# A change to a kernel

A Trainium2 kernel in Tile for eight cores. Each change is traced through the code before it is run; then its result is given, and at the end why.

## The reference

~~~python
import numpy as np
import jax
import jax.numpy as jnp
def _softmax(x, axis=-1):
    return jax.nn.softmax(x, axis=axis)
def _gelu(x):
    return jax.nn.gelu(x, approximate=True)
def _silu(x):
    return jax.nn.silu(x)
def _sigmoid(x):
    return jax.nn.sigmoid(x)
def _layernorm(x, axis=-1, eps=1e-05):
    m = jnp.mean(x, axis=axis, keepdims=True)
    v = jnp.var(x, axis=axis, keepdims=True)
    return (x - m) / jnp.sqrt(v + eps)
def _scatter_add(tgt, idx, src, axis=0):
    return tgt.at[idx].add(src)
def _segment_sum(src, seg, n):
    return jax.ops.segment_sum(src, seg, n)
kernel_name = 'mk_macaron_d1_jaxref_r4_5ff95c'
def setup_float32(seed: int=0):
    np.random.seed(seed)
    _w = jnp.asarray
    def _L0_attn_setup():
        import jax, jax.numpy as jnp
        import numpy as np
        CHUNK = 32
        key = jax.random.key(0)
        ks = jax.random.split(key, 7)
        B, T, D = (4, 2048, 256)
        s = 1.0 / np.sqrt(D)
        return {'x': jax.random.normal(ks[0], (B, T, D), jnp.float32), 'W_q': jax.random.normal(ks[1], (D, D), jnp.float32) * s, 'W_k': jax.random.normal(ks[2], (D, D), jnp.float32) * s, 'W_v': jax.random.normal(ks[3], (D, D), jnp.float32) * s, 'W_g': jax.random.normal(ks[4], (D, D), jnp.float32) * s, 'W_o': jax.random.normal(ks[5], (D, D), jnp.float32) * s, 'log_decay': jax.random.normal(ks[6], (D,), jnp.float32) * 0.1}
    _L0_attn_in = _L0_attn_setup()
    def _L0_ffn_setup():
        import jax, jax.numpy as jnp
        import numpy as np
        B, N, D = (4, 1024, 256)
        E, S, F = (16, 64, 512)
        DO = 256
        EPS = 1e-05
        def _layernorm(x, g, b):
            mu = jnp.mean(x, axis=-1, keepdims=True)
            var = jnp.mean(jnp.square(x - mu), axis=-1, keepdims=True)
            return (x - mu) * jax.lax.rsqrt(var + EPS) * g + b
        key = jax.random.key(0)
        ks = jax.random.split(key, 8)
        d = {'x': jax.random.normal(ks[0], (B, N, D), dtype=jnp.float32), 'norm_g': jnp.ones((D,), jnp.float32), 'norm_b': jnp.zeros((D,), jnp.float32), 'slot_g': jnp.ones((D,), jnp.float32), 'slot_b': jnp.zeros((D,), jnp.float32), 'scale': jnp.ones((1,), jnp.float32), 'slot_embeds': jax.random.normal(ks[1], (E, S, D), jnp.float32) / np.sqrt(D), 'Wg': jax.random.normal(ks[2], (E, D, F), jnp.float32) * np.sqrt(2.0 / (D + F)), 'bg': jnp.zeros((E, F), jnp.float32), 'Wu': jax.random.normal(ks[3], (E, D, F), jnp.float32) * np.sqrt(2.0 / (D + F)), 'bu': jnp.zeros((E, F), jnp.float32), 'Wd': jax.random.normal(ks[4], (E, F, DO), jnp.float32) * np.sqrt(2.0 / (F + DO)), 'bd': jnp.zeros((E, DO), jnp.float32)}
        return d
    _L0_ffn_in = _L0_ffn_setup()
    _d = {'L0_attn_x': _L0_attn_in['x'], 'L0_attn_W_q': _L0_attn_in['W_q'], 'L0_attn_W_k': _L0_attn_in['W_k'], 'L0_attn_W_v': _L0_attn_in['W_v'], 'L0_attn_W_g': _L0_attn_in['W_g'], 'L0_attn_W_o': _L0_attn_in['W_o'], 'L0_attn_log_decay': _L0_attn_in['log_decay'], 'L0_ffn_norm_g': _L0_ffn_in['norm_g'], 'L0_ffn_norm_b': _L0_ffn_in['norm_b'], 'L0_ffn_slot_g': _L0_ffn_in['slot_g'], 'L0_ffn_slot_b': _L0_ffn_in['slot_b'], 'L0_ffn_scale': _L0_ffn_in['scale'], 'L0_ffn_slot_embeds': _L0_ffn_in['slot_embeds'], 'L0_ffn_Wg': _L0_ffn_in['Wg'], 'L0_ffn_bg': _L0_ffn_in['bg'], 'L0_ffn_Wu': _L0_ffn_in['Wu'], 'L0_ffn_bu': _L0_ffn_in['bu'], 'L0_ffn_Wd': _L0_ffn_in['Wd'], 'L0_ffn_bd': _L0_ffn_in['bd']}
    _x0 = _d['L0_attn_x']
    _d['L0_attn_x'] = jax.random.normal(jax.random.fold_in(jax.random.key(0), 1), (4, 2048, 256), dtype=_x0.dtype)
    del _x0
    return _d
def reference_float32(L0_attn_x, L0_attn_W_q, L0_attn_W_k, L0_attn_W_v, L0_attn_W_g, L0_attn_W_o, L0_attn_log_decay, L0_ffn_norm_g, L0_ffn_norm_b, L0_ffn_slot_g, L0_ffn_slot_b, L0_ffn_scale, L0_ffn_slot_embeds, L0_ffn_Wg, L0_ffn_bg, L0_ffn_Wu, L0_ffn_bu, L0_ffn_Wd, L0_ffn_bd):
    def _L0_attn_ref(x, W_q, W_k, W_v, W_g, W_o, log_decay):
        import jax, jax.numpy as jnp
        import numpy as np
        CHUNK = 32
        B, T, D = x.shape
        C = CHUNK
        nc = T // C
        Q = x @ W_q.T
        K = x @ W_k.T
        V = x @ W_v.T
        decay = jax.lax.stop_gradient(jax.nn.sigmoid(log_decay[0]))
        pos = jnp.arange(C, dtype=x.dtype)
        diff = pos[:, None] - pos[None, :]
        mask = jnp.where(diff >= 0, decay ** diff, jnp.zeros((), x.dtype))
        Qc = Q.reshape(B, nc, C, D)
        Kc = K.reshape(B, nc, C, D)
        Vc = V.reshape(B, nc, C, D)
        S = jnp.einsum('bncd,bnkd->bnck', Qc, Kc) * mask
        O = jnp.einsum('bnck,bnkd->bncd', S, Vc).reshape(B, T, D)
        gate = jax.nn.sigmoid(x @ W_g.T)
        out = gate * O @ W_o.T + x
        return out
    def _L0_ffn_ref(x, norm_g, norm_b, slot_g, slot_b, scale, slot_embeds, Wg, bg, Wu, bu, Wd, bd):
        import jax, jax.numpy as jnp
        import numpy as np
        B, N, D = (4, 1024, 256)
        E, S, F = (16, 64, 512)
        DO = 256
        EPS = 1e-05
        def _layernorm(x, g, b):
            mu = jnp.mean(x, axis=-1, keepdims=True)
            var = jnp.mean(jnp.square(x - mu), axis=-1, keepdims=True)
            return (x - mu) * jax.lax.rsqrt(var + EPS) * g + b
        x = _layernorm(x, norm_g, norm_b)
        se = _layernorm(slot_embeds, slot_g, slot_b) * scale
        logits = jnp.einsum('bnd,esd->bnes', x, se)
        dispatch = jax.nn.softmax(logits, axis=1)
        combine = jax.nn.softmax(logits.reshape(x.shape[0], x.shape[1], -1), axis=-1)
        slots = jnp.einsum('bnd,bnes->besd', x, dispatch)
        gate = jax.nn.gelu(jnp.einsum('besd,edf->besf', slots, Wg) + bg[None, :, None, :], approximate=False)
        up = jnp.einsum('besd,edf->besf', slots, Wu) + bu[None, :, None, :]
        eout = jnp.einsum('besf,efo->beso', gate * up, Wd) + bd[None, :, None, :]
        eout = eout.reshape(eout.shape[0], -1, eout.shape[-1])
        return jnp.einsum('bns,bso->bno', combine, eout)
    x = L0_attn_x
    x = x + 0.5 * _L0_ffn_ref(_layernorm(x, axis=-1), L0_ffn_norm_g, L0_ffn_norm_b, L0_ffn_slot_g, L0_ffn_slot_b, L0_ffn_scale, L0_ffn_slot_embeds, L0_ffn_Wg, L0_ffn_bg, L0_ffn_Wu, L0_ffn_bu, L0_ffn_Wd, L0_ffn_bd)
    x = x + _L0_attn_ref(_layernorm(x, axis=-1), L0_attn_W_q, L0_attn_W_k, L0_attn_W_v, L0_attn_W_g, L0_attn_W_o, L0_attn_log_decay)
    x = x + 0.5 * _L0_ffn_ref(_layernorm(x, axis=-1), L0_ffn_norm_g, L0_ffn_norm_b, L0_ffn_slot_g, L0_ffn_slot_b, L0_ffn_scale, L0_ffn_slot_embeds, L0_ffn_Wg, L0_ffn_bg, L0_ffn_Wu, L0_ffn_bu, L0_ffn_Wd, L0_ffn_bd)
    return x
_drawn_inputs = setup_float32
def setup_float32(seed=0):
    import zlib
    import numpy as np
    out = dict(_drawn_inputs(seed))
    spreads = {'L0_ffn_norm_g': (1.0, 0.2),
     'L0_ffn_norm_b': (0.0, 0.1),
     'L0_ffn_slot_g': (1.0, 0.2),
     'L0_ffn_slot_b': (0.0, 0.1),
     'L0_ffn_bg': (0.0, 0.1),
     'L0_ffn_bu': (0.0, 0.1),
     'L0_ffn_bd': (0.0, 0.1)}
    factors = {}
    for name, (base, spread) in spreads.items():
        noise = np.random.default_rng([zlib.crc32(name.encode()), seed]).standard_normal(out[name].shape)
        drawn = base * np.exp(spread * noise) if base else spread * noise
        out[name] = jnp.asarray(drawn.astype(out[name].dtype))
    for name, factor in factors.items():
        out[name] = (out[name] * factor).astype(out[name].dtype)
    return out
def setup_inputs():
    return {k: jnp.asarray(v).astype(jnp.bfloat16) for k, v in setup_float32(0).items()}
def reference(**inputs):
    out = reference_float32(**{k: v.astype(jnp.float32) for k, v in inputs.items()})
    return jax.tree.map(lambda v: v.astype(jnp.bfloat16), out)
~~~

## The kernel

This version passes the check below. Parts that the changes do not touch are left out, as marked.

~~~python
import concourse.bass as bass
import numpy as np
from contextlib import contextmanager
import concourse.tile as tile
from concourse import mybir
from concourse.libnrt import get_dma_mask_from_physical, logical_to_physical_core_id
from concourse.libnrt import PhysicalAddress
ACT = mybir.ActivationFunctionType
OP = mybir.AluOpType
AX = mybir.AxisListType
F32 = mybir.dt.float32
BF = mybir.dt.bfloat16
ENG = mybir.EngineType
D = 256
NT = 8
EPS = 1e-5
HOP = 0.16
LOOK = 0.1
NCH = 8
def input_shard_spec():
    ab = ("core_a", "core_b")
    return {
        "L0_attn_x": (ab, "hbm", None),
        "L0_ffn_Wg": ("hbm", None, None),
        "L0_ffn_Wu": ("hbm", None, None),
        "L0_ffn_Wd": ("hbm", None, None),
        "L0_ffn_bg": ("hbm", None),
        "L0_ffn_bu": ("hbm", None),
        "L0_ffn_bd": ("hbm", None),
    }
def _peer(arm, rank):
    base = arm.logical - arm.logical % 8
    phys = logical_to_physical_core_id(base + rank, arm.node_id_4)
    pa = PhysicalAddress.from_phys(phys)
    mask = get_dma_mask_from_physical(arm.pa.phys, phys)
    return dict(pid=pa.pnc, routing_id=pa.rid, dma_engine_mask=mask)
class _Op:
    __slots__ = ("eng", "fn", "dur", "lat", "deps", "idx", "start", "end", "prio", "succ", "nb")
def _is_ap(v):
    return hasattr(v, "tensor") and hasattr(v, "ap") and hasattr(v, "offset")
# ... lines 41 to 49 left out
    idx = np.zeros(1, dtype=np.int64)
    for st, n in dims[1:]:
        idx = (idx[:, None] + st * np.arange(n)[None, :]).reshape(-1)
    idx = np.unique(idx + off) * sz // 2
    if sz == 4:
        idx = np.concatenate([idx, idx + 1])
    return ap.tensor.name, p0 // 32, (p0 + np_ - 1) // 32, idx
class _Eng:
    def __init__(self, rec, name, real):
        self._r, self._n, self._e = rec, name, real
    def __getattr__(self, m):
        real = getattr(self._e, m)
        def call(*a, **k):
            self._r.record(self._n, m, real, a, k)
        return call
class _Rec:
    def __init__(self, tc):
        nc = tc.nc
        self.tc = tc
        self.ops = []
        self.last = {}
        self._grp = None
        self.V = _Eng(self, "DVE", nc.vector)
        self.S = _Eng(self, "ACT", nc.scalar)
        self.P = _Eng(self, "POOL", nc.gpsimd)
        self.T = _Eng(self, "PE", nc.tensor)
        self.Y = _Eng(self, "SP", nc.sync)
    def _state(self, name):
        if name not in self.last:
            self.last[name] = ({}, {})
        return self.last[name]
    def _touch(self, op, ap, write):
        b = _bytes(ap)
        if b is None:
            return
        name, q0, q1, idx = b
        wr, rd = self._state(name)
        for q in range(q0, q1 + 1):
            for g in set((idx // 2).tolist()):
# ... lines 89 to 96 left out
                else:
                    rd.setdefault(key, []).append(op.idx)
    def op(self, eng, fn, reads=(), writes=(), dur=0.1, lat=0.0, nb=0):
        o = _Op()
        o.eng, o.fn, o.dur, o.lat, o.nb = eng, fn, dur, lat, nb
        o.deps, o.idx, o.succ = set(), len(self.ops), []
        self.ops.append(o)
        for r in reads:
            self._touch(o, r, False)
        for w in writes:
            self._touch(o, w, True)
        o.deps.discard(o.idx)
        return o
# ... lines 110 to 169 left out
    def group(self):
        self._grp = []
        yield
        g, self._grp = self._grp, None
        def go():
            for c in g:
                c[0]()
        self.op("PE", go, [r for c in g for r in c[1]], [w for c in g for w in c[2]],
                sum(c[3] for c in g), g[-1][4])
    @staticmethod
    def _hop(o, q):
        if o.nb:
            return 0.0
        if o.eng == q.eng:
            return 0.0 if o.eng == "PE" else 0.13
        return HOP + o.lat
    def schedule(self):
        ops = self.ops
        for o in ops:
            for d in o.deps:
                ops[d].succ.append(o.idx)
        for o in reversed(ops):
            best = 0.0
            for s in o.succ:
                t = ops[s]
                best = max(best, self._hop(o, t) + t.prio)
            if o.nb:
                best += 2.0 + o.nb / 345e3 if o.eng != "POOL" else 0.7 + o.nb / 345e3
            o.prio = o.dur + best
        free = {}
        left = [len(o.deps) for o in ops]
        avail = {}
        ready = {}
        for o in ops:
            if not left[o.idx]:
                ready.setdefault(o.eng, []).append((0.0, o.idx))
        done = 0
        order = []
        dma = 0.0
        while done < len(ops):
            best = None
            for e, lst in ready.items():
                if not lst:
                    continue
                f = free.get(e, 0.0)
                t = max(f, min(r for r, _ in lst))
                if best is None or t < best[0]:
                    best = (t, e)
            t, e = best
            lst = ready[e]
            cand = [(-ops[i].prio, i, r) for r, i in lst if r <= t + LOOK]
            _, i, r = min(cand)
            t = max(t, r)
            lst.remove((r, i))
            o = ops[i]
            o.start, o.end = t, t + o.dur
            free[e] = o.end
            fin = o.end
            if o.nb:
                dma = max(dma, o.end + 0.7) + o.nb / 345e3
                fin = dma + (0.9 if e in ("SP", "ACT") else 0.1)
            order.append(i)
            done += 1
            for s in o.succ:
                q = ops[s]
                avail[s] = max(avail.get(s, 0.0), fin + self._hop(o, q))
                left[s] -= 1
                if not left[s]:
                    ready.setdefault(q.eng, []).append((avail[s], s))
        self.est = max(o.end for o in ops)
        return order
    def run(self):
        order = self.schedule()
        E = ENG
        with self.tc.manual_schedule(engines={E.PE, E.Activation, E.DVE, E.Pool, E.SP}):
            for i in order:
                self.ops[i].fn()
def kernel(tc, ins, outs):
    with tc.sbuf_pool(name="const", bufs=1) as cp, \
         tc.psum_pool(name="ps", bufs=1) as pp:
        _body(tc, ins, outs, cp, pp)
def _body(tc, ins, outs, cp, pp):
    nc = tc.nc
    ins = {k: v[:] for k, v in ins.items()}
    out = outs[0][:]
    slsend = [cp.tile([128, 4, 130], mybir.dt.int32, name="slsend")] * 2
    slrecv = [cp.tile([128, 4, 130], mybir.dt.int32, name=f"slrecv{k}") for k in range(2)]
    eown = [cp.tile([128, 4, 256], BF, name="eown")] * 2
    erecv = [cp.tile([128, 4, 256], BF, name=f"erecv{k}") for k in range(2)]
    orecv = cp.tile([128, NCH, 7, NT // NCH, 256], BF, name="orecv")
    osend = cp.tile([128, NT, D], BF, name="sb")
    wTa = cp.tile([128, 8, 129], mybir.dt.int32, name="wTa")
# ... lines 262 to 265 left out
    ) as cc:
        R = _Rec(tc)
# ... lines 268 to 270 left out
def _main(tc, nc, R, ins, out, cp, pp, cc, sems, slsend, slrecv, eown, erecv, orecv, osend, wTa):
    V, S, P, T, Y = R.V, R.S, R.P, R.T, R.Y
    rots = {}
    def rot(name, shape, dt, n):
        if name not in rots:
            rots[name] = [[cp.tile(shape, dt, name=f"{name}{k}") for k in range(n)], 0]
        r = rots[name]
        r[1] += 1
        return r[0][(r[1] - 1) % n]
    def const(name, shape, dt):
        return cp.tile(shape, dt, name=name)
    ps = pp.tile([128, 8, 512], F32, name="ps")
    def bank(b, lo=0, hi=512):
        return ps[:, b, lo:hi]
    def bank2(b):
        return ps[:, b:b + 2, :].rearrange("p b c -> p (b c)")
    def bankh(b, lo=0, hi=1024):
        return ps[:, b, :].bitcast(BF)[:, lo:hi]
    qn = {}
    def quarter(b):
        q = qn.get(b, 0)
        qn[b] = q + 1
        return bankh(b, (q % 4) * 256, (q % 4) * 256 + 256)
    def swap(dst, src, sem):
        box = {}
        def send():
            for arm in tc.SwitchCoreId([ENG.Pool], n=128):
                rank = arm.logical % 8
                to = _peer(arm, rank ^ 1)
                cc.remote_dma(dst, src, remote_sem=sem, **to)
                box["inc"] = bin(to["dma_engine_mask"]).count("1")
        def wait():
            cc.wait_inc(sem, box["inc"], acquire=[dst])
        s = R.op("POOL", send, [src], [], 0.5, 0.0, src.nbytes())
        w = R.op("POOL", wait, [src], [dst], 0.05)
        w.deps.add(s.idx)
        return s
    xb = const("xb", [128, NT, D], BF)
    xv = ins["L0_attn_x"].flatten_outer_dims().rearrange("(i p) d -> p i d", p=128)
    for lo, hi in ((0, 2), (2, 5), (5, 8)):
        Y.dma_start(xb[:, lo:hi, :], xv[:, lo:hi, :])
    rows = const("rows", [128, 4, D], BF)
    scl = const("scl", [128, 1], BF)
    S.dma_start(scl[:], ins["L0_ffn_scale"].unsqueeze(0).broadcast_to([128, 1]))
    for k, nm in ((0, "slot_g"), (2, "norm_g"), (3, "norm_b"), (1, "slot_b")):
        S.dma_start(rows[:, k, :], ins["L0_ffn_" + nm].unsqueeze(0).broadcast_to([128, D]))
    sb = osend
    sev = ins["L0_ffn_slot_embeds"].flatten_outer_dims()
    def load_se():
        pid = nc.sync.partition_id()
        own = nc.sync.snap(pid * 128)
        nc.sync.dma_start(sb[:, 0, :], sev[bass.ds(own, 128), :])
    R.op("SP", load_se, [], [sb[:, 0]], 1.5, 0.0, 65536)
    ldt = const("ldt", [128, 1], BF)
    Y.dma_start(ldt[:], ins["L0_attn_log_decay"][0:1].unsqueeze(0).broadcast_to([128, 1]))
    gbr = const("gbr", [4, 128], BF)
    for q, nm in enumerate(["norm_g", "norm_b"]):
        Y.dma_start(gbr[2 * q:2 * q + 2, :], ins["L0_ffn_" + nm].rearrange("(k p) -> k p", p=128))
    bdt = const("bdt", [128, 4, D], BF)
    bdv = ins["L0_ffn_bd"].rearrange("(j e) d -> e j d", e=2)
    for e in range(2):
        Y.dma_start(bdt[64 * e:64 * e + 64], bdv[e:e + 1].broadcast_to([64, 4, D]))
    bgu = const("bgu", [128, 2, 4, 128], BF)
    P.memset(bgu[:], 0.0)
    wat = {}
    for nm in ["W_q", "W_k", "W_v", "W_g", "W_o"]:
        wat[nm] = const("n" + nm, [128, 2, D], BF)
        Y.dma_start(wat[nm][:], ins["L0_attn_" + nm].rearrange("(k p) d -> p k d", p=128))
    for q, nm in enumerate(["bg", "bu"]):
        Y.dma_start(bgu[0:8, q], ins["L0_ffn_" + nm].rearrange("(j e) (f p) -> (e f) j p", e=2, p=128))
    wg = const("wg", [128, 8, 2, 512], BF)
    wu = const("wu", [128, 8, 2, 512], BF)
    wd = const("wd", [128, 4, 4, 2, 256], BF)
    ident = const("ident", [128, 128], BF)
    def mk_ident():
        g = nc.gpsimd
        g.memset(ident[:], 1.0)
        g.affine_select(out=ident[:], in_=ident[:], compare_op=OP.is_equal, fill=0.0, base=0,
                        pattern=[[-1, 128]], channel_multiplier=1)
    R.op("POOL", mk_ident, [], [ident[:]], 0.5)
    mhalf = const("mhalf", [128, NT], F32)
    P.memset(mhalf[:], -0.5)
    xh = const("xh", [128, NT, 258], BF)
    P.memset(xh[:, :, 128:129], 1.0)
    P.memset(xh[:, :, 257:258], 0.0)
    sel = const("sel", [128, 512], BF)
    def mk_sel():
        g = nc.gpsimd
        g.memset(sel[:], 1.0)
        g.affine_select(out=sel[:], in_=sel[:], compare_op=OP.is_ge, fill=0.0, base=0,
                        pattern=[[1, 512]], channel_multiplier=-64)
        g.affine_select(out=sel[:], in_=sel[:], compare_op=OP.is_ge, fill=0.0, base=63,
                        pattern=[[-1, 512]], channel_multiplier=64)
    R.op("POOL", mk_sel, [], [sel[:]], 2.0)
    def stats(srcs, a, b):
        k = len(srcs)
        st = rot("bn", [128, 4, 6], F32, 8)
        mv = rot("mv", [128, 4, 2], F32, 8)
        r = rot("r", [128, 4], F32, 8)
        t = rot("rst", [128, 4], F32, 8)
        for q, s_ in enumerate(srcs):
            V.bn_stats(st[:, q, :], s_)
            V.bn_aggr(mv[:, q, :], st[:, q, :])
        P.tensor_scalar(t[:, 0:k], mv[:, 0:k, 1], a, b, op0=OP.mult, op1=OP.add)
        P.tensor_tensor(r[:, 0:k], t[:, 0:k], mhalf[:, 0:k], op=OP.pow)
        return mv, r
    sclf = const("sclf", [128, 1], F32)
    V.tensor_copy(sclf[:], scl[:])
    GN = const("GN", [128, D], F32)
    GB = const("GB", [128, D], F32)
    BN = const("BN", [128, 258], F32)
    tb = rot("lc", [128, 1024], BF, 2)[:, 0:512].bitcast(F32)
    sg = const("sg", [128, 4], F32)
    Dm = [const(f"Dm{k}", [128, NT, 512], BF) for k in range(2)]
    P.memset(BN[:, 128:129], 0.0)
    V.scalar_tensor_tensor(GN[:], in0=rows[:, 0, :], scalar=sclf[:], in1=rows[:, 2, :],
                           op0=OP.mult, op1=OP.mult)
    V.scalar_tensor_tensor(GB[:], in0=rows[:, 0, :], scalar=sclf[:], in1=rows[:, 3, :],
                           op0=OP.mult, op1=OP.mult)
    V.tensor_reduce(sg[:, 0:1], GB[:], axis=AX.X, op=OP.add)
    V.tensor_scalar(sg[:, 1:2], sg[:, 0:1], -1.0, None, op0=OP.mult)
    V.scalar_tensor_tensor(tb[:, 0:256], in0=rows[:, 1, :], scalar=sclf[:], in1=rows[:, 3, :],
                           op0=OP.mult, op1=OP.mult)
    V.tensor_reduce(sg[:, 2:3], tb[:, 0:256], axis=AX.X, op=OP.add)
    V.scalar_tensor_tensor(tb[:, 0:256], in0=rows[:, 1, :], scalar=sclf[:], in1=rows[:, 2, :],
                           op0=OP.mult, op1=OP.mult)
    V.tensor_scalar(BN[:, 0:128], tb[:, 0:128], tb[:, 255:256], None, op0=OP.subtract)
    V.tensor_scalar(BN[:, 129:257], tb[:, 128:256], tb[:, 255:256], None, op0=OP.subtract)
    wD = const("wD", [128, 2, 512], BF)
    wm = const("wm", [128, 129], mybir.dt.int32)
    jk = const("jk", [128, D], BF)
    def wr(h, k):
        return wTa[:, 4 * h:4 * h + 4, k * 64:(k + 1) * 64].bitcast(BF)
    def cv(h):
        return wTa[:, 4 * h:4 * h + 4, 128:129].bitcast(F32)[:, :, 0]
    def se_tile(mv, r):
        se = sb[:, 0, :]
        u = Dm[0][:, 0, :].bitcast(F32)
        t = Dm[1][:].rearrange("p a b -> p (a b)")[:, 0:516].bitcast(F32)
        sm = const("sm", [128, 4], F32)
        V.scalar_tensor_tensor(u, in0=se, scalar=mv[:, 0, 0:1], in1=GN[:],
                               op0=OP.subtract, op1=OP.mult)
        V.scalar_tensor_tensor(sm[:, 1:2], in0=u[:, 255:256], scalar=-1.0, in1=r[:, 0:1],
                               op0=OP.mult, op1=OP.mult)
        V.tensor_tensor_reduce(out=jk[:], in0=se, in1=GB[:], scale=1.0, scalar=0.0,
                               op0=OP.mult, op1=OP.add, accum_out=sm[:, 0:1])
        V.scalar_tensor_tensor(sm[:, 2:3], in0=mv[:, 0, 0:1], scalar=sg[:, 1:2], in1=sm[:, 0:1],
                               op0=OP.mult, op1=OP.add)
        V.tensor_scalar(t[:, 128:129], sm[:, 2:3], r[:, 0:1], sg[:, 2:3], op0=OP.mult, op1=OP.add)
        V.tensor_copy(wm[:, 128:129].bitcast(F32), t[:, 128:129])
        S.activation(t.rearrange("p (a b) -> p a b", b=129)[:, :, 0:128],
                     u.rearrange("p (a b) -> p a b", b=128), ACT.Identity,
                     scale=r[:, 0:1], bias=sm[:, 1:2])
        wl = const("wl", [128, D], BF)
        V.tensor_tensor(wl[:], t[:, 0:256], BN[:, 0:256], op=OP.add)
        pt = quarter(7)
        for k in range(2):
            T.transpose(pt[:, k * 128:(k + 1) * 128], wl[:, k * 128:(k + 1) * 128], ident[:])
        S.copy(wm[:, 0:128].bitcast(BF), pt)
    def spread():
        def place(t, rank):
            return (4 if rank % 2 == t // 4 else 0) + t % 4
        box = set()
        def send():
            for arm in tc.SwitchCoreId([ENG.Pool], n=128):
                rank = arm.logical % 8
                tot = 0
                for x in (1, 2, 3, 4, 5, 6, 7):
                    to = _peer(arm, rank ^ x)
                    cc.remote_dma(wTa[:, place(rank, rank ^ x)], wm[:], remote_sem=sems[6], **to)
                    src = logical_to_physical_core_id(arm.logical - rank + (rank ^ x), arm.node_id_4)
                    tot += bin(get_dma_mask_from_physical(src, arm.pa.phys)).count("1")
                box.add(tot)
                me = place(rank, rank)
                nc.gpsimd.tensor_copy(wTa[:, me, 0:128].bitcast(BF), wm[:, 0:128].bitcast(BF))
                nc.gpsimd.tensor_copy(wTa[:, me, 128:129].bitcast(F32), wm[:, 128:129].bitcast(F32))
            assert len(box) == 1, box
        def wait():
            cc.wait_inc(sems[6], min(box), acquire=[wTa[:]])
        s_ = R.op("POOL", send, [wm[:]], [], 2.5, 0.0, 66048 * 7)
        w = R.op("POOL", wait, [wm[:]], [wTa[:]], 0.5)
        w.deps.add(s_.idx)
        return s_
    x1 = const("x1", [128, NT, D], F32)
    xT = const("xT", [128, NT, 2, 128], BF)
    CT = const("CT", [128, NT, 8, 128], BF)
# ... lines 457 to 460 left out
    def ffn_in(i, src, mv, r, q, pt, lb, ct_copy):
        V.tensor_scalar(
            xh[:, i, :].rearrange("p (a b) -> p a b", b=129)[:, :, 0:128],
            src.rearrange("p (a b) -> p a b", b=128),
            mv[:, q, 0:1], r[:, q:q + 1], op0=OP.subtract, op1=OP.mult)
        for k in range(2):
            T.transpose(pt[:, k * 128:(k + 1) * 128], xh[:, i, k * 128:(k + 1) * 128], ident[:])
        S.copy(xT[:, i].rearrange("p k s -> p (k s)"), pt)
        L = bank2(lb)
        for h in range(2):
            with R.group():
                for k in range(2):
                    T.matmul(L[:, h * 512:(h + 1) * 512].rearrange("p (a b) -> p a b", b=128),
                             lhsT=xT[:, i, k, :], rhs=wr(h, k), start=(k == 0), stop=(k == 1))
        lc = run if i == 0 else rot("lc", [128, 1024], BF, 2)
        V.tensor_scalar(lc[:], L, -1.0, None, op0=OP.mult, op1=OP.min,
                        accum_out=negm[:, i:i + 1])
        C = rot("C", [128, 1024], BF, 3)
        S.activation(C[:], L, ACT.Exp, bias=negm[:, i:i + 1], accum_out=csum[:, i:i + 1])
        if i:
            V.tensor_tensor(run[:], run[:], lc[:], op=OP.min)
        dst = CT[:, i].rearrange("p t n -> p (t n)")
        for ct, lo, n, copies in ct_copy:
            for st in range(lo, lo + n):
                T.transpose(ct[:, (st - lo) * 128:(st - lo + 1) * 128],
                            C[:, st * 128:(st + 1) * 128], ident[:])
            for eng, a, b in copies:
                eng(dst[:, a:b], ct[:, a - lo * 128:b - lo * 128])
    dum = const("dum", [128, 2], F32)
    def ffn_mid(f):
        rr = rot("rr", [128, NT], F32, 2)
        rB = rot("rB", [128, NT], BF, 2)
        rS = rot("rS", [128, NT], F32, 2)
        for h in range(2):
            pt = bankh(4, h * 512, h * 512 + 512)
            hs = slice(4 * h, 4 * h + 4)
            for q in range(4):
                st = 4 * h + q
                T.transpose(pt[:, q * 128:(q + 1) * 128], run[:, st * 128:(st + 1) * 128], ident[:])
            V.tensor_reduce(rS[:, hs], pt.rearrange("p (t n) -> p t n", t=4), axis=AX.X, op=OP.min)
            V.tensor_tensor(rB[:, hs], rS[:, hs], cv(h), op=OP.add)
            for q in range(4):
                T.matmul(ps[0:1, 5, q * 128:(q + 1) * 128] if h == 0 else ps[0:1, 6, q * 128:(q + 1) * 128],
                         lhsT=rB[:, 4 * h + q:4 * h + q + 1], rhs=ident[:], start=True, stop=True)
            (V.tensor_copy if h == 0 else S.copy)(wD[0:1, h, :], ps[0:1, 5 + h, :])
        V.tensor_copy(rr[:], rB[:])
        nd = 0
        for h in range(2):
            for g in range(4):
                L = bank2((0, 2, 6)[nd % 3])
                nd += 1
                for q in range(2):
                    i = 2 * g + q
                    with R.group():
                        T.matmul(L[:, q * 512:(q + 1) * 512].rearrange("p (a b) -> p a b", b=128),
                                 lhsT=xT[:, i, 0, :], rhs=wr(h, 0), start=True, stop=False)
                        T.matmul(L[:, q * 512:(q + 1) * 512], lhsT=xT[:, i, 1, :],
                                 rhs=wD[:, h, :], start=False, stop=True)
                S.activation(Dm[h][:, 2 * g:2 * g + 2, :].rearrange("p q s -> p (q s)"), L, ACT.Exp)
            if h == 0:
                for j in range(4):
                    acc = bank(4 + j % 2)
                    with R.group():
                        for i in range(NT):
                            T.matmul(acc[:, 0:257], lhsT=Dm[0][:, i, j * 128:(j + 1) * 128],
                                     rhs=xh[:, i, 0:257], start=(i == 0), stop=(i == NT - 1))
                    V.tensor_copy(slsend[f][:, j, 0:128].bitcast(BF).rearrange("p (a b) -> p a b", b=128),
# ... lines 528 to 606 left out
    def combine(f, i, b, split):
        acc = bank(b, 0, 256)
        def part(sts):
            with R.group():
                for st in sts:
                    src = eown[f] if st >= 4 else erecv[f]
                    T.matmul(acc, lhsT=CT[:, i, st, :], rhs=src[:, st % 4, :],
                             start=(st == 4), stop=(st == 3))
        if split:
            part((4, 5, 6))
            part((7,))
            part((0, 1, 2))
            part((3,))
        else:
            part((4, 5, 6, 7, 0, 1, 2, 3))
        return acc
    se_tile(*stats([sb[:, 0, :]], 1.0, EPS))
    xch = spread()
    P.memset(wg[:, 0, 0, 0:1], 0.0)
    R.ops[-1].deps.add(xch.idx)
    wgv = ins["L0_ffn_Wg"].rearrange("e (k p) f -> p e k f", p=128)
    wuv = ins["L0_ffn_Wu"].rearrange("e (k p) f -> p e k f", p=128)
    first_w = len(R.ops)
    for e in range(8):
        Y.dma_start(wg[:, e], wgv[:, e])
        Y.dma_start(wu[:, e], wuv[:, e])
        Y.dma_start(wd[:, e // 2, :, e % 2, :],
                    ins["L0_ffn_Wd"][e].rearrange("(f p) o -> p f o", p=128))
    for n_, o in enumerate(R.ops[first_w:]):
        if n_:
            o.deps.add(first_w + n_ - 1)
    xs = []
    for g in range(4):
        xs.append(stats([xb[:, 2 * g + q, :] for q in range(2)], 1.0 + EPS, EPS * EPS))
    for h in range(2):
        P.tensor_copy(wD[:, h, :].rearrange("p (a b) -> p a b", b=128), wr(h, 1))
    for i in range(NT):
        mv, r = xs[i // 2]
        ffn_in(i, xb[:, i, :], mv, r, i % 2, quarter(4), 2 * (i % 2),
               [(bankh(5 + i % 2), 0, 8, [(S.copy, 0, 768), (V.tensor_copy, 768, 1024)])])
    gbf = const("gbf", [128, 4], F32)
    pt = quarter(7)
    T.transpose(pt[:, 0:4], gbr[:], ident[0:4, 0:4])
    V.tensor_copy(gbf[:], pt[:, 0:4])
    Am = const("Am", [128, 2, D], BF)
    for it in range(2):
        pa = bank(7, it * 256, it * 256 + 256)
        with R.group():
            for o in range(2):
                T.matmul(pa, lhsT=wat["W_q"][:, o, it * 128:(it + 1) * 128],
                         rhs=wat["W_k"][:, o, :], start=(o == 0), stop=(o == 1))
        S.copy(Am[:, it, :], pa)
    wTt = {}
    for n_, nm in enumerate(["W_v", "W_g", "W_o"]):
        wTt[nm] = const("t" + nm, [128, 2, D], BF)
        pt = bankh(7, (n_ % 2) * 512, (n_ % 2) * 512 + 512)
        for it in range(2):
            for o in range(2):
                T.transpose(pt[:, it * 256 + o * 128:it * 256 + (o + 1) * 128],
                            wat[nm][:, o, it * 128:(it + 1) * 128], ident[:])
        S.copy(wTt[nm][:].rearrange("p k d -> p (k d)"), pt)
    mask = const("mask", [128, 4, 32], F32)
    dif = const("dif", [128, 32], F32)
    dec = const("dec", [128, 1], F32)
    dps = const("dps", [128, 32], F32)
    pw = const("pw", [128, 32], F32)
    P.memset(mask[:], 0.0)
    def mk_dif():
        for b in range(4):
            nc.gpsimd.iota(dif[32 * b:32 * b + 32, :], pattern=[[1, 32]], base=0,
                           channel_multiplier=-1, allow_small_or_imprecise_dtypes=True)
    R.op("POOL", mk_dif, [], [dif[:]], 0.6)
    S.activation(dec[:], ldt[:], ACT.Tanh, scale=0.5)
    V.tensor_scalar(dec[:], dec[:], 0.5, 0.5, op0=OP.mult, op1=OP.add)
    V.tensor_scalar(dps[:], dif[:], 0.0, None, op0=OP.max)
    V.tensor_scalar(dif[:], dif[:], 0.0, 0.5, op0=OP.is_ge, op1=OP.mult)
    P.tensor_tensor(pw[:], dec[:].broadcast_to([128, 32]), dps[:], op=OP.pow)
    R.ops[-1].deps.update(o.idx for o in R.ops[xch.idx:-1] if o.eng == "PE")
    P.tensor_tensor(pw[:], pw[:], dif[:], op=OP.mult)
    for b in range(4):
        P.tensor_copy(mask[32 * b:32 * b + 32, b, :], pw[32 * b:32 * b + 32, :])
    ffn_mid(0)
    def first(i, b, split):
        acc = combine(0, i, b, split)
        V.scalar_tensor_tensor(x1[:, i, :], in0=acc, scalar=crec[:, i:i + 1],
                               in1=xb[:, i, :], op0=OP.mult, op1=OP.add)
    def attn_tile(i):
        if i >= 5:
            first(i, 4, False)
        mv, r = stats([x1[:, i, :]], 1.0, EPS)
        y = rot("y", [128, D], BF, 3)
        V.tensor_scalar(y[:], x1[:, i, :], mv[:, 0, 0:1], r[:, 0:1],
                        op0=OP.subtract, op1=OP.mult)
        P.tensor_tensor(x1[:, i, :], x1[:, i, :], y[:], op=OP.add)
        pt = bankh(6, 512, 768)
        for k in range(2):
# ... lines 703 to 728 left out
        S.copy(vb[:], pv[:, 0:256])
        sT = rot("sTa", [128, 128], BF, 3)
        V.tensor_tensor(sT[:], po[:, 0:128], mask[:].rearrange("p a b -> p (a b)"), op=OP.mult)
        for k in range(2):
            T.matmul(po[:, k * 128:(k + 1) * 128], lhsT=vb[:, k * 128:(k + 1) * 128],
                     rhs=sT[:], start=True, stop=True)
        go = rot("go", [128, 2, 128], BF, 3)
        V.scalar_tensor_tensor(go[:].rearrange("p k s -> p (k s)"), in0=th[:], scalar=1.0,
                               in1=po[:, 0:256], op0=OP.add, op1=OP.mult)
        with R.group():
            for k in range(2):
                T.matmul(po[:, 256:512], lhsT=go[:, k, :], rhs=wTt["W_o"][:, k, :],
                         start=(k == 0), stop=(k == 1))
        V.tensor_tensor(x1[:, i, :], x1[:, i, :], po[:, 256:512], op=OP.add)
        mv2, r2 = stats([x1[:, i, :]], 1.0 + EPS, EPS * EPS)
        ffn_in(i, x1[:, i, :], mv2, r2, 0, bankh(6, 768, 1024), 2 * (i % 2),
               [(bankh(4, 512, 1024), 4 * h, 4, [(S.copy, 512 * h, 512 * h + 512)]) for h in range(2)])
    for i in range(5):
        first(i, (4, 0, 1, 2, 3)[i], True)
    for i in range(NT):
        attn_tile(i)
    ffn_mid(1)
    TPC = NT // NCH
    ov = out.flatten_outer_dims().rearrange("(r i p) d -> p r i d", r=8, i=NT, p=128)
    def gather(c):
        lo, hi = c * TPC, (c + 1) * TPC
# ... lines 755 to 773 left out
    order = const("order", [128, 1], F32)
    LAG = 2
# ... lines 776 to 784 left out
~~~

## The check

Each version is built for the chip and then run in the instruction-level simulator with its race detector on. The run must end, and the outputs must be finite and agree with the reference within bounds. A version can fail by a data race, a semaphore race, a deadlock, NaN or inf, wrong values, a read of memory that it has not written, or a refusal by the build. The simulator fills memory that was never written with NaN and refuses most reads of bytes that still belong to an earlier tile. Tile gives a tile its slot at its first write; tiles of one tag take their slots in the order in which the code first writes them, while other ready work may be reordered; a deadlock over slots is found when the kernel is built.

## Change 1, to the kernel above

~~~diff
--- before.py
+++ after.py
@@ -21,6 +21,7 @@
     ab = ("core_a", "core_b")
     return {
         "L0_attn_x": (ab, "hbm", None),
+        "L0_ffn_slot_embeds": (("core_a", "core_b", "hbm"), None, None),
         "L0_ffn_Wg": ("hbm", None, None),
         "L0_ffn_Wu": ("hbm", None, None),
         "L0_ffn_Wd": ("hbm", None, None),
@@ -69,6 +70,7 @@
         self.ops = []
         self.last = {}
         self._grp = None
+        self.fills = []
         self.V = _Eng(self, "DVE", nc.vector)
         self.S = _Eng(self, "ACT", nc.scalar)
         self.P = _Eng(self, "POOL", nc.gpsimd)
@@ -186,6 +188,7 @@
     def schedule(self):
         ops = self.ops
         for o in ops:
+            o.end = None
             for d in o.deps:
                 ops[d].succ.append(o.idx)
         for o in reversed(ops):
@@ -222,6 +225,14 @@
             t = max(t, r)
             lst.remove((r, i))
             o = ops[i]
+            if e == "PE":
+                for first, stop, fn in self.fills:
+                    if any(ops[x].end is None for x in first) or ops[stop].end is not None:
+                        continue
+                    c = max([free.get(e, 0.0)] + [ops[x].end + 0.3 for x in first])
+                    while c + 0.5 < t:
+                        order.append(fn)
+                        c += 0.16
             o.start, o.end = t, t + o.dur
             free[e] = o.end
             fin = o.end
@@ -243,7 +254,7 @@
         E = ENG
         with self.tc.manual_schedule(engines={E.PE, E.Activation, E.DVE, E.Pool, E.SP}):
             for i in order:
-                self.ops[i].fn()
+                (i if callable(i) else self.ops[i].fn)()
 def kernel(tc, ins, outs):
     with tc.sbuf_pool(name="const", bufs=1) as cp, \
          tc.psum_pool(name="ps", bufs=1) as pp:
@@ -307,20 +318,15 @@
         return s
     xb = const("xb", [128, NT, D], BF)
     xv = ins["L0_attn_x"].flatten_outer_dims().rearrange("(i p) d -> p i d", p=128)
+    sb = osend
+    Y.dma_start(sb[:, 0, :], ins["L0_ffn_slot_embeds"].flatten_outer_dims())
     for lo, hi in ((0, 2), (2, 5), (5, 8)):
         Y.dma_start(xb[:, lo:hi, :], xv[:, lo:hi, :])
     rows = const("rows", [128, 4, D], BF)
     scl = const("scl", [128, 1], BF)
+    for k, nm in ((2, "norm_g"), (0, "slot_g"), (1, "slot_b"), (3, "norm_b")):
+        S.dma_start(rows[:, k, :], ins["L0_ffn_" + nm].unsqueeze(0).broadcast_to([128, D]))
     S.dma_start(scl[:], ins["L0_ffn_scale"].unsqueeze(0).broadcast_to([128, 1]))
-    for k, nm in ((0, "slot_g"), (2, "norm_g"), (3, "norm_b"), (1, "slot_b")):
-        S.dma_start(rows[:, k, :], ins["L0_ffn_" + nm].unsqueeze(0).broadcast_to([128, D]))
-    sb = osend
-    sev = ins["L0_ffn_slot_embeds"].flatten_outer_dims()
-    def load_se():
-        pid = nc.sync.partition_id()
-        own = nc.sync.snap(pid * 128)
-        nc.sync.dma_start(sb[:, 0, :], sev[bass.ds(own, 128), :])
-    R.op("SP", load_se, [], [sb[:, 0]], 1.5, 0.0, 65536)
     ldt = const("ldt", [128, 1], BF)
     Y.dma_start(ldt[:], ins["L0_attn_log_decay"][0:1].unsqueeze(0).broadcast_to([128, 1]))
     gbr = const("gbr", [4, 128], BF)
@@ -331,13 +337,10 @@
     for e in range(2):
         Y.dma_start(bdt[64 * e:64 * e + 64], bdv[e:e + 1].broadcast_to([64, 4, D]))
     bgu = const("bgu", [128, 2, 4, 128], BF)
-    P.memset(bgu[:], 0.0)
     wat = {}
     for nm in ["W_q", "W_k", "W_v", "W_g", "W_o"]:
         wat[nm] = const("n" + nm, [128, 2, D], BF)
         Y.dma_start(wat[nm][:], ins["L0_attn_" + nm].rearrange("(k p) d -> p k d", p=128))
-    for q, nm in enumerate(["bg", "bu"]):
-        Y.dma_start(bgu[0:8, q], ins["L0_ffn_" + nm].rearrange("(j e) (f p) -> (e f) j p", e=2, p=128))
     wg = const("wg", [128, 8, 2, 512], BF)
     wu = const("wu", [128, 8, 2, 512], BF)
     wd = const("wd", [128, 4, 4, 2, 256], BF)
@@ -361,7 +364,6 @@
                         pattern=[[1, 512]], channel_multiplier=-64)
         g.affine_select(out=sel[:], in_=sel[:], compare_op=OP.is_ge, fill=0.0, base=63,
                         pattern=[[-1, 512]], channel_multiplier=64)
-    R.op("POOL", mk_sel, [], [sel[:]], 2.0)
     def stats(srcs, a, b):
         k = len(srcs)
         st = rot("bn", [128, 4, 6], F32, 8)
@@ -375,54 +377,41 @@
         P.tensor_tensor(r[:, 0:k], t[:, 0:k], mhalf[:, 0:k], op=OP.pow)
         return mv, r
     sclf = const("sclf", [128, 1], F32)
-    V.tensor_copy(sclf[:], scl[:])
     GN = const("GN", [128, D], F32)
     GB = const("GB", [128, D], F32)
-    BN = const("BN", [128, 258], F32)
-    tb = rot("lc", [128, 1024], BF, 2)[:, 0:512].bitcast(F32)
-    sg = const("sg", [128, 4], F32)
+    BN = const("BN", [128, D], F32)
+    sg = const("sg", [128, 8], F32)
+    jk = const("jk", [128, D], BF)
+    jk2 = const("jk2", [128, D], BF)
     Dm = [const(f"Dm{k}", [128, NT, 512], BF) for k in range(2)]
-    P.memset(BN[:, 128:129], 0.0)
-    V.scalar_tensor_tensor(GN[:], in0=rows[:, 0, :], scalar=sclf[:], in1=rows[:, 2, :],
-                           op0=OP.mult, op1=OP.mult)
-    V.scalar_tensor_tensor(GB[:], in0=rows[:, 0, :], scalar=sclf[:], in1=rows[:, 3, :],
-                           op0=OP.mult, op1=OP.mult)
-    V.tensor_reduce(sg[:, 0:1], GB[:], axis=AX.X, op=OP.add)
-    V.tensor_scalar(sg[:, 1:2], sg[:, 0:1], -1.0, None, op0=OP.mult)
-    V.scalar_tensor_tensor(tb[:, 0:256], in0=rows[:, 1, :], scalar=sclf[:], in1=rows[:, 3, :],
-                           op0=OP.mult, op1=OP.mult)
-    V.tensor_reduce(sg[:, 2:3], tb[:, 0:256], axis=AX.X, op=OP.add)
-    V.scalar_tensor_tensor(tb[:, 0:256], in0=rows[:, 1, :], scalar=sclf[:], in1=rows[:, 2, :],
-                           op0=OP.mult, op1=OP.mult)
-    V.tensor_scalar(BN[:, 0:128], tb[:, 0:128], tb[:, 255:256], None, op0=OP.subtract)
-    V.tensor_scalar(BN[:, 129:257], tb[:, 128:256], tb[:, 255:256], None, op0=OP.subtract)
     wD = const("wD", [128, 2, 512], BF)
     wm = const("wm", [128, 129], mybir.dt.int32)
-    jk = const("jk", [128, D], BF)
     def wr(h, k):
         return wTa[:, 4 * h:4 * h + 4, k * 64:(k + 1) * 64].bitcast(BF)
     def cv(h):
         return wTa[:, 4 * h:4 * h + 4, 128:129].bitcast(F32)[:, :, 0]
-    def se_tile(mv, r):
+    def se_tile():
         se = sb[:, 0, :]
         u = Dm[0][:, 0, :].bitcast(F32)
-        t = Dm[1][:].rearrange("p a b -> p (a b)")[:, 0:516].bitcast(F32)
-        sm = const("sm", [128, 4], F32)
+        mv, r = stats([se], 1.0, EPS)
+        V.tensor_tensor(GN[:], rows[:, 0, :], rows[:, 2, :], op=OP.mult)
         V.scalar_tensor_tensor(u, in0=se, scalar=mv[:, 0, 0:1], in1=GN[:],
                                op0=OP.subtract, op1=OP.mult)
-        V.scalar_tensor_tensor(sm[:, 1:2], in0=u[:, 255:256], scalar=-1.0, in1=r[:, 0:1],
-                               op0=OP.mult, op1=OP.mult)
-        V.tensor_tensor_reduce(out=jk[:], in0=se, in1=GB[:], scale=1.0, scalar=0.0,
-                               op0=OP.mult, op1=OP.add, accum_out=sm[:, 0:1])
-        V.scalar_tensor_tensor(sm[:, 2:3], in0=mv[:, 0, 0:1], scalar=sg[:, 1:2], in1=sm[:, 0:1],
-                               op0=OP.mult, op1=OP.add)
-        V.tensor_scalar(t[:, 128:129], sm[:, 2:3], r[:, 0:1], sg[:, 2:3], op0=OP.mult, op1=OP.add)
-        V.tensor_copy(wm[:, 128:129].bitcast(F32), t[:, 128:129])
-        S.activation(t.rearrange("p (a b) -> p a b", b=129)[:, :, 0:128],
-                     u.rearrange("p (a b) -> p a b", b=128), ACT.Identity,
-                     scale=r[:, 0:1], bias=sm[:, 1:2])
-        wl = const("wl", [128, D], BF)
-        V.tensor_tensor(wl[:], t[:, 0:256], BN[:, 0:256], op=OP.add)
+        P.tensor_tensor(BN[:], rows[:, 1, :], rows[:, 2, :], op=OP.mult)
+        V.tensor_tensor(GB[:], rows[:, 0, :], rows[:, 3, :], op=OP.mult)
+        V.scalar_tensor_tensor(jk[:], in0=se, scalar=mv[:, 0, 0:1], in1=GB[:],
+                               op0=OP.subtract, op1=OP.mult, accum_out=sg[:, 0:1])
+        V.tensor_tensor_reduce(out=jk2[:], in0=rows[:, 1, :], in1=rows[:, 3, :], scale=1.0, scalar=0.0,
+                               op0=OP.mult, op1=OP.add, accum_out=sg[:, 1:2])
+        S.copy(sclf[:], scl[:])
+        V.scalar_tensor_tensor(GN[:], in0=u, scalar=r[:, 0:1], in1=BN[:], op0=OP.mult, op1=OP.add)
+        wl = const("wl", [128, 258], BF)
+        V.tensor_scalar(wl[:].rearrange("p (a b) -> p a b", b=129)[:, :, 0:128],
+                        GN[:].rearrange("p (a b) -> p a b", b=128), GN[:, 255:256], sclf[:],
+                        op0=OP.subtract, op1=OP.mult)
+        S.activation(sg[:, 2:3], sg[:, 0:1], ACT.Identity, scale=r[:, 0:1], bias=sg[:, 1:2])
+        S.activation(wl[:, 128:129], sg[:, 2:3], ACT.Copy, scale=sclf[:])
+        S.activation(wm[:, 128:129].bitcast(F32), sg[:, 2:3], ACT.Copy, scale=sclf[:])
         pt = quarter(7)
         for k in range(2):
             T.transpose(pt[:, k * 128:(k + 1) * 128], wl[:, k * 128:(k + 1) * 128], ident[:])
@@ -467,6 +456,7 @@
             T.transpose(pt[:, k * 128:(k + 1) * 128], xh[:, i, k * 128:(k + 1) * 128], ident[:])
         S.copy(xT[:, i].rearrange("p k s -> p (k s)"), pt)
         L = bank2(lb)
+        mark.setdefault("L", len(R.ops))
         for h in range(2):
             with R.group():
                 for k in range(2):
@@ -487,6 +477,10 @@
             for eng, a, b in copies:
                 eng(dst[:, a:b], ct[:, a - lo * 128:b - lo * 128])
     dum = const("dum", [128, 2], F32)
+    mark = {}
+    def warm(b):
+        return lambda: nc.tensor.matmul(bank(b, 0, 256), lhsT=ident[:], rhs=xb[:, 0, :],
+                                        start=True, stop=True)
     def ffn_mid(f):
         rr = rot("rr", [128, NT], F32, 2)
         rB = rot("rB", [128, NT], BF, 2)
@@ -509,6 +503,8 @@
             for g in range(4):
                 L = bank2((0, 2, 6)[nd % 3])
                 nd += 1
+                if nd == 3:
+                    R.fills.append((mark["free7"], len(R.ops), warm(7)))
                 for q in range(2):
                     i = 2 * g + q
                     with R.group():
@@ -620,8 +616,16 @@
         else:
             part((4, 5, 6, 7, 0, 1, 2, 3))
         return acc
-    se_tile(*stats([sb[:, 0, :]], 1.0, EPS))
+    se_tile()
     xch = spread()
+    def after_xch():
+        R.ops[-1].deps.add(xch.idx)
+    P.memset(bgu[:], 0.0)
+    after_xch()
+    for q, nm in enumerate(["bg", "bu"]):
+        Y.dma_start(bgu[0:8, q], ins["L0_ffn_" + nm].rearrange("(j e) (f p) -> (e f) j p", e=2, p=128))
+    R.op("POOL", mk_sel, [], [sel[:]], 1.6)
+    after_xch()
     P.memset(wg[:, 0, 0, 0:1], 0.0)
     R.ops[-1].deps.add(xch.idx)
     wgv = ins["L0_ffn_Wg"].rearrange("e (k p) f -> p e k f", p=128)
@@ -647,7 +651,9 @@
     gbf = const("gbf", [128, 4], F32)
     pt = quarter(7)
     T.transpose(pt[:, 0:4], gbr[:], ident[0:4, 0:4])
+    after_xch()
     V.tensor_copy(gbf[:], pt[:, 0:4])
+    gbf_op = R.ops[-1].idx
     Am = const("Am", [128, 2, D], BF)
     for it in range(2):
         pa = bank(7, it * 256, it * 256 + 256)
@@ -655,6 +661,7 @@
             for o in range(2):
                 T.matmul(pa, lhsT=wat["W_q"][:, o, it * 128:(it + 1) * 128],
                          rhs=wat["W_k"][:, o, :], start=(o == 0), stop=(o == 1))
+        after_xch()
         S.copy(Am[:, it, :], pa)
     wTt = {}
     for n_, nm in enumerate(["W_v", "W_g", "W_o"]):
@@ -664,7 +671,9 @@
             for o in range(2):
                 T.transpose(pt[:, it * 256 + o * 128:it * 256 + (o + 1) * 128],
                             wat[nm][:, o, it * 128:(it + 1) * 128], ident[:])
+                after_xch()
         S.copy(wTt[nm][:].rearrange("p k d -> p (k d)"), pt)
+    wo_op = R.ops[-1].idx
     mask = const("mask", [128, 4, 32], F32)
     dif = const("dif", [128, 32], F32)
     dec = const("dec", [128, 1], F32)
@@ -676,6 +685,7 @@
             nc.gpsimd.iota(dif[32 * b:32 * b + 32, :], pattern=[[1, 32]], base=0,
                            channel_multiplier=-1, allow_small_or_imprecise_dtypes=True)
     R.op("POOL", mk_dif, [], [dif[:]], 0.6)
+    after_xch()
     S.activation(dec[:], ldt[:], ACT.Tanh, scale=0.5)
     V.tensor_scalar(dec[:], dec[:], 0.5, 0.5, op0=OP.mult, op1=OP.add)
     V.tensor_scalar(dps[:], dif[:], 0.0, None, op0=OP.max)
@@ -685,6 +695,8 @@
     P.tensor_tensor(pw[:], pw[:], dif[:], op=OP.mult)
     for b in range(4):
         P.tensor_copy(mask[32 * b:32 * b + 32, b, :], pw[32 * b:32 * b + 32, :])
+    R.fills.append(([xch.idx], mark["L"], warm(6)))
+    mark["free7"] = [gbf_op, wo_op]
     ffn_mid(0)
     def first(i, b, split):
         acc = combine(0, i, b, split)
@@ -740,6 +752,7 @@
                 T.matmul(po[:, 256:512], lhsT=go[:, k, :], rhs=wTt["W_o"][:, k, :],
                          start=(k == 0), stop=(k == 1))
         V.tensor_tensor(x1[:, i, :], x1[:, i, :], po[:, 256:512], op=OP.add)
+        mark["free7"] = [R.ops[-1].idx]
         mv2, r2 = stats([x1[:, i, :]], 1.0 + EPS, EPS * EPS)
         ffn_in(i, x1[:, i, :], mv2, r2, 0, bankh(6, 768, 1024), 2 * (i % 2),
                [(bankh(4, 512, 1024), 4 * h, 4, [(S.copy, 512 * h, 512 * h + 512)]) for h in range(2)])
~~~

### Trace

1. Hunks in diff order.
   - `input_shard_spec`: `L0_ffn_slot_embeds` is sharded over three axes on dim 0.
   - `_Rec`: `fills` list; `schedule` resets `end` and inserts callables before PE ops; `run` calls them.
   - Loads: `sb[:, 0, :]` by a plain DMA; `rows` and `scl` reordered.
   - `bgu` memset, its DMAs and `mk_sel` move after `spread()`.
   - Setup: `BN` [128,256], `sg` [128,8], new `jk2`, `wl` [128,258]; `tb` and `sm` are gone; `se_tile` is rewritten.
   - `ffn_in` sets `mark["L"]`; `warm(b)` writes `bank(b, 0, 256)`; `ffn_mid` registers a fill on bank 7.
   - `after_xch()` deps on POOL and PE ops; a fill on bank 6; `mark["free7"]` set twice.

2. Shard. The tensor is (16, 64, 256), so eight shards give [2, 64, 256], flattened [128, 256], which fits `sb[:, 0, :]`. The old load took rows `pid * 128`. Is the shard index equal to the rank? `L0_attn_x` has batch over (core_a, core_b) and T over hbm, and the output view `(r i p) d` with r=8, 1024 rows each, runs in (a, b, hbm) order. `place` and `rank ^ 1` treat the low bit as the half. The new spec uses that axis order, so shard r holds rows 128r.

3. `se_tile` arithmetic. Rows: 0 slot_g, 1 slot_b, 2 norm_g, 3 norm_b. `u = (se-m)*g*ng`; `GN = u*r + b*ng`; `wl = (GN - GN[255])*scale`. The old form is `r*(u-u255) + scale*(b*ng - its element 255)`, with scale inside the old GN. Both agree. `GN` is reused as output after `u` consumed it, on the same recorded engine stream with a RAW/WAW record.
   The constant: `sg0 = sum((se-m)*g*nb)`, `sg1 = sum(b*nb)`, `sg2 = r*sg0+sg1`, times scale. The old path gives `r*(sum(se*GB) - m*sum(GB)) + sg[2]`. Equal.

4. Layout of `wl`. The view `b=129` writes columns 0..127 and 129..256; column 128 gets the constant. The transposes read 0..127 and 128..255. All were written. Column 256 is feature 255, which is zero after subtraction and is not read. `xh` has 1.0 in column 128, so row 128 carries the constant, as with `t` and `BN[:, 128]=0` before.

5. Operand legality. Vector inputs all start at partition 0, so no quadrant mismatch. Pointer scalars `GN[:, 255:256]` and `sclf` are both F32, meeting the one-dtype rule of the Trainium skill's page on DVE scalar operands. `S.activation` takes scale and bias as [P,1] pointers. `scalar_tensor_tensor` with `accum_out` has `op1=OP.mult`; does the accumulator sum or multiply? The Trainium skill does not say, and the printed code has no other such call. This stays an open risk. GPSIMD multiplies SBUF operands only.

6. Who reads moved data? `sel` and `bgu` are not read in `se_tile`, `spread` or `ffn_in`; their printed readers are absent, and lines 528 to 606 inside `ffn_mid` come after the new writes. The `bgu` DMAs are recorded after the memset, so the write-after-write dependency goes the right way. `sclf` is now written by `S.copy` before both its ACT readers and `wl`.

7. `after_xch`. `R.ops[-1]` after `with R.group()` is the group op, because `self.op` runs at its exit. All such ops have an index above `xch.idx`, and `xch` depends only on earlier ops, so no cycle arises. Semaphore values in `spread` and `swap` are unchanged.

8. Scheduler. `end` is a slot and is reset to None for all; `first` indices and `stop` are ints below `len(ops)` by schedule time. `mark` is bound before any call of `ffn_in`. Integers are not callable, so `run` chooses rightly. `done` counts ops only. The fn is appended before `order.append(i)`, hence before the PE op, and every op in its `first` list is already placed.

9. Does a warm matmul read unwritten bytes? `ident` was needed by the `wl` transposes, which precede `xch`. `xb[:, 0, :]` comes from the second SP DMA, ready at time 0 and placed microseconds before `xch`. The call is inside the Tile context like the other `nc` calls, so dependencies on semaphores are drawn by Tile.

10. Fill on bank 6: from `xch` to the first L group. Does bank 6 hold anything live? i=0 uses pt bank 4, L banks 0 and 1, ct bank 5. The ct of i=1 is bank 6, but needs its C, hence its own L group and an exp; i=0 outranks it by index or priority. `gbf`, `Am` and `wTt` use bank 7. Nothing live.

11. Fill on bank 7, f=0: after `gbf_op` and `wo_op`. The warm output is bytes 0..1023. W_v and W_o use bankh 0..511, those bytes; W_o's copy closes them, and Am it=0 comes before by reuse. W_g and Am it=1 use the other half. `start=True` clears bits over the whole bank, as the Trainium skill's PSUM page states, but the only accumulating user there, Am it=1, is one group and cannot be split, and the bf16 transposes there never accumulate.

12. Stop of that fill: nd goes 0, 1, 2 giving banks 0, 2, 6; `stop` is the q=0 group (i=4, bank 6). The q=1 group (i=5) writes bank 7. Can q=1 go first, followed by a warm matmul over its result? q=0 also needs the ACT copy out of `ps[0:1, 6]`, which q=1 does not. Rough model times: h=0 transposes 0.3, h=1 transposes 0.6; DVE reduces h=0 to about 1.15; the add is ready at 1.28, outside `LOOK`, so the h=1 reduce runs to 1.8. Both adds end near 2.0, PE rows near 2.5, DVE copies wD h=0 until about 3.2, and ACT, still without exps, copies h=1 until about 3.3. Groups for g=0 and g=1 then occupy PE until about 5. So bank 6 is free before q=0 is due; q=0 outranks q=1 by tie on index. An overwrite would further need an idle gap above 0.5 between them. Not closed by a dependency, but by the model's order.

13. f=1: `free7` is the last `x1` add of tile 7. Bank 7's use in `attn_tile` is in lines left out; that add reads `po`, so tile 7's chain is over. Tile 6's read is earlier in the usual order. The `stop` logic is as in step 12.

14. Space: `jk2` adds 512 bytes, other changes are tens of bytes; the total cannot be formed from the printed lines.

15. Weighing. No certain fault was found. The riskiest new access is the `warm(7)` write against the q=1 group of bank 7, held off by q=0 being placed first; next is `accum_out` with `op1=OP.mult`, where a wrong reduction would give wrong values. The forecast is a pass.

Verdict before the run: it passes the check (chance of passing: 76 in 100).

### Result

The version passed the check.

## Why change 1 passed

A near version gave wrong values:

~~~text
AssertionError: relative error 4.465505e-01 > 2e-2
assert 0.4465504517219064 < 0.02
~~~

From that version to this one:

~~~diff
--- before.py
+++ after.py
@@ -383,4 +383,5 @@
     sg = const("sg", [128, 8], F32)
     jk = const("jk", [128, D], BF)
+    jk2 = const("jk2", [128, D], BF)
     Dm = [const(f"Dm{k}", [128, NT, 512], BF) for k in range(2)]
     wD = const("wD", [128, 2, 512], BF)
@@ -397,19 +398,19 @@
         V.scalar_tensor_tensor(u, in0=se, scalar=mv[:, 0, 0:1], in1=GN[:],
                                op0=OP.subtract, op1=OP.mult)
-        V.tensor_tensor(BN[:], rows[:, 1, :], rows[:, 2, :], op=OP.mult)
-        V.tensor_copy(sclf[:], scl[:])
+        P.tensor_tensor(BN[:], rows[:, 1, :], rows[:, 2, :], op=OP.mult)
+        V.tensor_tensor(GB[:], rows[:, 0, :], rows[:, 3, :], op=OP.mult)
+        V.scalar_tensor_tensor(jk[:], in0=se, scalar=mv[:, 0, 0:1], in1=GB[:],
+                               op0=OP.subtract, op1=OP.mult, accum_out=sg[:, 0:1])
+        V.tensor_tensor_reduce(out=jk2[:], in0=rows[:, 1, :], in1=rows[:, 3, :], scale=1.0, scalar=0.0,
+                               op0=OP.mult, op1=OP.add, accum_out=sg[:, 1:2])
+        S.copy(sclf[:], scl[:])
         V.scalar_tensor_tensor(GN[:], in0=u, scalar=r[:, 0:1], in1=BN[:], op0=OP.mult, op1=OP.add)
-        wl = const("wl", [128, D], BF)
-        V.tensor_scalar(wl[:], GN[:], GN[:, 255:256], sclf[:], op0=OP.subtract, op1=OP.mult)
-        V.tensor_tensor_reduce(out=GB[:], in0=rows[:, 0, :], in1=rows[:, 3, :], scale=1.0, scalar=0.0,
-                               op0=OP.mult, op1=OP.add, accum_out=sg[:, 0:1])
-        V.tensor_tensor_reduce(out=jk[:], in0=se, in1=GB[:], scale=1.0, scalar=0.0,
-                               op0=OP.mult, op1=OP.add, accum_out=sg[:, 1:2])
-        V.tensor_tensor_reduce(out=jk[:], in0=rows[:, 1, :], in1=rows[:, 3, :], scale=1.0, scalar=0.0,
-                               op0=OP.mult, op1=OP.add, accum_out=sg[:, 2:3])
-        S.activation(sg[:, 3:4], sg[:, 0:1], ACT.Copy, scale=-1.0)
-        S.activation(sg[:, 4:5], mv[:, 0, 0:1], ACT.Identity, scale=sg[:, 3:4], bias=sg[:, 1:2])
-        S.activation(sg[:, 5:6], sg[:, 4:5], ACT.Identity, scale=r[:, 0:1], bias=sg[:, 2:3])
-        S.activation(wm[:, 128:129].bitcast(F32), sg[:, 5:6], ACT.Copy, scale=sclf[:])
+        wl = const("wl", [128, 258], BF)
+        V.tensor_scalar(wl[:].rearrange("p (a b) -> p a b", b=129)[:, :, 0:128],
+                        GN[:].rearrange("p (a b) -> p a b", b=128), GN[:, 255:256], sclf[:],
+                        op0=OP.subtract, op1=OP.mult)
+        S.activation(sg[:, 2:3], sg[:, 0:1], ACT.Identity, scale=r[:, 0:1], bias=sg[:, 1:2])
+        S.activation(wl[:, 128:129], sg[:, 2:3], ACT.Copy, scale=sclf[:])
+        S.activation(wm[:, 128:129].bitcast(F32), sg[:, 2:3], ACT.Copy, scale=sclf[:])
         pt = quarter(7)
         for k in range(2):
~~~

The layout of `wl` is where this most easily breaks. `ffn_in` writes `xh` in two blocks of 128 with stride 129, and column 128 holds 1.0. The transpose of columns 128 to 255 therefore puts the constant in row 0 and features 128 to 254 in rows 1 to 127. The weight side must match. The new `wl` is `[128, 258]` and is written through `rearrange("p (a b) -> p a b", b=129)[:, :, 0:128]`, with its constant stored by `S.activation(wl[:, 128:129], ...)`.

Feature 255 can be left out. `GN[:, 255:256]` is subtracted from every weight, and the normalised input sums to zero over its features.

The near version had `wl = const("wl", [128, D], BF)`, written contiguously. The same transposes then put features 128 to 255 in rows 0 to 127 of the second half. Feature 128's weight met the 1.0, and each later weight met its neighbour's input. The constant was absent from that half, although `wm[:, 128:129]` held it. All data was finite and ordered, which fits `relative error 4.465505e-01 > 2e-2`. Its constant, formed through `sg[:, 3:4]` to `sg[:, 5:6]`, is algebraically the same as the new one, so the layout is the difference that changes the mathematics. The rule comes from the code. The message names no line.

The trace in hindsight. Step 4 decided it, by following column 128 through the stride-129 view; step 3 settled the algebra.

Step 5 left open whether `accum_out` sums when `op1=OP.mult`. The pass supports a sum in the simulator; the chip is not run. Step 12 rested on guessed durations: `record` is left out, and no dependency keeps `warm(7)` off a q=1 result. The pass shows only that this schedule did no damage. The order of tile 6's read in step 13 was also assumed, with part of `attn_tile` left out. Step 15 called the fill the riskiest access, whereas the near run failed on the layout that step 4 had closed.

To carry over. When a change rebuilds a matmul operand that carries a constant in an inserted column, write out which feature each row holds on both operands after the transposes, and check that the constant is stored in every copy that is read.
